# A change to a kernel

A Trainium2 kernel in raw Bass. Each change is traced through the code before it is run; then its result is given, and at the end why.

## The inputs

From the reference program:

~~~python
kernel_name = 'mk_hybrid_d1_jaxref_r8_76cd62'
~~~

The reference program's inputs, by name, type and shape:

~~~text
L0_attn_a_hidden_states: float32 [2, 1024, 512]
L0_attn_a_w_q_down: float32 [512, 192]
L0_attn_a_w_q_up_nope: float32 [192, 4096]
L0_attn_a_w_q_up_rope: float32 [192, 2048]
L0_attn_a_w_kv_down: float32 [512, 64]
L0_attn_a_w_k_rope: float32 [512, 64]
L0_attn_a_w_uk: float32 [4096, 64]
L0_attn_a_w_uv: float32 [4096, 64]
L0_attn_a_w_out: float32 [4096, 512]
L0_attn_b_Wq: float32 [512, 512]
L0_attn_b_Wkv: float32 [512, 256]
L0_attn_b_Wo: float32 [512, 512]
L0_attn_b_bo: float32 [512]
L0_ffn_Wq: float32 [64, 512]
L0_ffn_Wr: float32 [48, 64]
L0_ffn_aux_keys: float32 [128, 64]
L0_ffn_aux_values: float32 [128, 512]
L0_ffn_Wvd: float32 [32, 512]
L0_ffn_Wvu: float32 [512, 32]
L0_ffn_Wu1: float32 [128, 512]
L0_ffn_bu1: float32 [128]
L0_ffn_Wu2: float32 [1, 128]
L0_ffn_bu2: float32 [1]
L0_ffn_gate_w1: float32 []
L0_ffn_gate_bias: float32 []
L0_ffn_log_rel: float32 [128]
~~~

## The kernel

This version passes the check below. Parts that the changes do not touch are left out, as marked.

~~~python
from contextlib import ExitStack
import numpy as np
import concourse.bass as bass
from concourse import mybir
F32 = mybir.dt.float32
BF16 = mybir.dt.bfloat16
ALU = mybir.AluOpType
ACT = mybir.ActivationFunctionType
AX = mybir.AxisListType.X
P = 128
D = 512
KD = D // P
NB = 2
S = 1024
T = NB * S
NT = T // P
TB = S // P
EPS = 1e-5
NEG = -1e30
H = 32
QL = 192
QC = QL // 2
KVL = 64
DN = 128
DR = 64
# ... lines 26 to 28 left out
G = 8
HD = 16
REP = H // G
BOT, RDIM, NSLOT, VB = 64, 48, 128, 32
UH = D // 4
RING_P = 4
LAG = 3
def groups_of(t):
    return [(0, t + 1)] if t < 4 else [(0, 4), (4, t + 1)]
class Shape:
    def __init__(self, heads, tiles_per_chunk, on_act):
        self.heads, self.tpc = heads, tiles_per_chunk
        self.units = [(b, t, h) for b in range(NB) for t in range(TB) for h in range(heads)]
        self.nu = len(self.units)
        self.chunks_per_batch = TB // tiles_per_chunk
        self.nchunk = NB * self.chunks_per_batch
        self.groups = []
        for u, (b, t, h) in enumerate(self.units):
            for j0, j1 in groups_of(t):
                self.groups.append((u, j0, j1, on_act(len(self.groups), u, j0, j1)))
        self.first_group = [next(n for n, g in enumerate(self.groups) if g[0] == u) for u in range(self.nu)]
        self.first_group.append(len(self.groups))
        assert len(self.groups) % 2 == 0
    def chunk_of(self, u):
        b, t, _ = self.units[u]
        return b * self.chunks_per_batch + t // self.tpc
    def last_unit(self, k):
        return (k + 1) * self.tpc * self.heads - 1
    def evacuated(self, n_groups, by_act):
        turn = sum(g[3] == by_act for g in self.groups)
        if n_groups < 0:
            return self.evacuated(n_groups + len(self.groups), by_act) - turn
        return sum(g[3] == by_act for g in self.groups[:n_groups])
def build(nc, io):
    top = ExitStack()
    with top:
        def keep(name, shape, dt=F32):
            return top.enter_context(nc.sbuf_tensor(name, shape, dt))
        X = keep("X", [P, NT, D])
        ident = keep("ident", [P, P])
        ident_b = keep("ident_b", [P, P], BF16)
        causal_b = keep("causal_b", [P, P], BF16)
        consts = dict(X=X, ident=ident, ident_b=ident_b, causal_b=causal_b)
        with ExitStack() as latent:
            kt = {n: latent.enter_context(nc.sbuf_tensor(n, s, F32)) for n, s in (
# ... lines 74 to 81 left out
        with ExitStack() as grouped:
            vtok = grouped.enter_context(nc.sbuf_tensor("vtok", [P, NB * G, TB, HD], F32))
            scratch = (nc.dram_tensor("query_parts", (3, D, T), BF16).ap(),
                       nc.dram_tensor("key_parts", (3, NB * G, HD, S), BF16).ap())
# ... lines 86 to 88 left out
def scope(nc, ctx, tag):
    def sb(name, shape, dt=F32):
        return ctx.enter_context(nc.sbuf_tensor(f"{tag}_{name}", shape, dt))
    def ps(name, shape, dt=F32):
        return ctx.enter_context(nc.psum_tensor(f"{tag}_{name}", shape, dt))
    held = []
    def clear():
        nc.clear_and_free_semaphores(held)
        nc.all_engine_barrier()
    ctx.callback(clear)
    def sem(name):
        held.append(nc.alloc_semaphore(f"{tag}_{name}"))
        return held[-1]
    return sb, ps, sem
class Norm:
    def __init__(self, nc, ctx, tag, X, ident):
        sb, ps, sem = scope(nc, ctx, tag)
        self.X, self.ident = X, ident
# ... lines 107 to 153 left out
def latent_inputs(nc, io, consts, kt):
    X, ident = consts["X"], consts["ident"]
    with ExitStack() as ctx:
        sb, ps, sem = scope(nc, ctx, "li")
# ... lines 158 to 170 left out
        w_loaded = sem("w_loaded")
# ... lines 172 to 180 left out
        block = ctx.enter_context(nc.Block())
        @block.sync
        def _(sp):
            for c in range(4):
                sp.dma_start(X[:, 4 * c:4 * c + 4, :], x_in[:, 4 * c:4 * c + 4, :]).then_inc(x_loaded[c], 16)
            sp.dma_start(cosk[:], io["cos_tok"]).then_inc(table_loaded, 16)
            sp.dma_start(sink[:], io["sin_tok"]).then_inc(table_loaded, 16)
        @block.gpsimd
        def _(pool):
            pool.dma_start(ident[:], io["identity"]).then_inc(const_loaded, 16)
            pool.dma_start(maskf[:], io["causal"]).then_inc(const_loaded, 16)
            pool.dma_start(wqd[:], io["w_q_down"].rearrange("(k p) n -> p k n", p=P)).then_inc(w_loaded, 16)
            pool.dma_start(wkv[:, :, 0:DR], io["w_k_rope"].rearrange("(k p) n -> p k n", p=P)).then_inc(w_loaded, 16)
            pool.dma_start(wkv[:, :, DR:P], io["w_kv_down"].rearrange("(k p) n -> p k n", p=P)).then_inc(w_loaded, 16)
            pool.wait_ge(const_loaded, 32)
            pool.tensor_copy(consts["ident_b"][:], ident[:]).then_inc(consts_cast, 1)
            pool.tensor_copy(consts["causal_b"][:], maskf[:]).then_inc(consts_cast, 1)
        @block.vector
        def _(dve):
# ... lines 200 to 214 left out
            for half, op in ((0, ALU.subtract), (1, ALU.add)):
                dve.wait_ge(prod_ready, 2 + 2 * half)
                to = ktok[:, :, 0:DR].rearrange("p t (q h i) -> p t q h i", q=2, h=2)[:, :, :, half, :]
                a, b = (tmp[:, 2 * half + n].rearrange("p t (q i) -> p t q i", q=2) for n in range(2))
                for q in range(2):
                    last = dve.tensor_tensor(to[:, :, q, :], a[:, :, q, :], b[:, :, q, :], op)
# ... lines 221 to 228 left out
        def _(act):
# ... lines 230 to 251 left out
        def _(pe):
# ... lines 253 to 292 left out
def attention_loop(nc, consts, shape, tag, turns, side):
    X, ident = consts["X"], consts["ident"]
    sh = shape
    NU, NGR, NK = sh.nu, len(sh.groups), sh.nchunk
    CW = sh.tpc * P
    M = P // sh.heads
    with ExitStack() as ctx:
        sb, ps, sem = scope(nc, ctx, tag)
        prob = sb("prob", [P, RING_P, S])
# ... lines 302 to 308 left out
        misc = ps("misc", [P, 2, 512])
        scores_ready = sem("scores_ready")
# ... lines 311 to 314 left out
        prob_ready = sem("prob_ready")
# ... lines 316 to 318 left out
        pv_ready = sem("pv_ready")
        head_out_ready = sem("head_out_ready")
        proj_ready = sem("proj_ready")
        x_added = sem("x_added")
        side.allocate(sb, sem, misc, scores_ready, pv_ready, proj_ready)
        items = list(side.items)
        for k in range(NK):
            at = sh.last_unit(k) + LAG + 1
            items.append((at % NU, "pv", k if at < NU else k - NK))
            for n in range(sh.tpc):
                at = sh.last_unit(k) + LAG + 2 + n
                items.append((at % NU, "proj", k * sh.tpc + n if at < NU else (k - NK) * sh.tpc + n))
        items.sort(key=lambda x: x[0])
# ... lines 332 to 338 left out
        def last_in_bank(item, first, last, draining=False):
            at = len(items) if draining else place(item)
# ... lines 341 to 357 left out
        def run(engine, step, drain):
            for s in range(NU):
                step(0, s, True, False)
            with engine.Fori(1, turns - 1) as i:
                for s in range(NU):
                    step(i, s, False, False)
            for s in range(NU):
                step(turns - 1, s, False, True)
            drain(turns)
        block = ctx.enter_context(nc.Block())
        @block.tensor
        def _(pe):
            side.tensor_setup(pe)
            def scores(i, s, first):
                b, t, h = sh.units[s]
                side.tensor_scores_wait(pe, i, s)
                if not (first and s < 2):
                    pe.wait_ge(exp_done, i * NU + s - 1)
                n = (t + 1) * P
                for c0 in range(0, n, 512):
                    c1 = min(c0 + 512, n)
                    lhsT, rhs = side.score_operands(b, t, h, c0, c1)
                    pe.matmul(score[:, s % 2, c0:c1], lhsT, rhs, start=True, stop=(c1 < n))
                pe.matmul(score[:, s % 2, n - P:n], consts["ident_b"][:], consts["causal_b"][:],
                          start=False, stop=True).then_inc(scores_ready, 1)
            def transposes(i, u):
                uu = u % NU
                pe.wait_ge(prob_ready, i * NU + u + 1)
                for g in range(sh.first_group[uu], sh.first_group[uu + 1]):
                    _, j0, j1, _ = sh.groups[g]
# ... lines 388 to 396 left out
            def pv(i, k, bank):
# ... lines 398 to 404 left out
                for j in range(jn):
                    q0 = max(0, j - c * sh.tpc) * P
                    for h in range(sh.heads):
                        last = pe.matmul(misc[h * M:(h + 1) * M, bank, q0:CW], side.value_operand(b, j, h),
                                         probT[:, kk % 2, h, j, q0:CW], start=(j == 0), stop=(j == jn - 1),
                                         skip_group_check=True)
# ... lines 411 to 446 left out
        def read_out(eng, copy, i, u, by_act):
            uu = u % NU
            k = sh.chunk_of(uu)
            _, t, h = sh.units[uu]
            for g in range(sh.first_group[uu], sh.first_group[uu + 1]):
                _, j0, j1, act_has = sh.groups[g]
# ... lines 453 to 459 left out
                q0 = (t % sh.tpc) * P
# ... lines 461 to 463 left out
        def _(dve):
# ... lines 465 to 467 left out
            def step(i, s, first, last):
# ... lines 469 to 471 left out
                dve.reduce_max(negmax[:, s % RING_P:s % RING_P + 1], score[:, s % 2, 0:n], AX,
                               negate=True).then_inc(negmax_ready, 1)
# ... lines 474 to 487 left out
            def add(i, item):
                n = item[2]
                tile = X[:, n % NT, :]
                dve.wait_ge(proj_ready, i * NT + n + 1)
                if not (isinstance(i, int) and i * NT + n == 0):
                    dve.wait_ge(x_added, i * NT + n)
                bank = place(item) % 2
                dve.tensor_tensor(tile, tile, misc[:, bank, :], ALU.add).then_inc(x_added, 1)
# ... lines 496 to 506 left out
            run(dve, step, drain)
        @block.scalar
        def _(act):
            side.scalar_setup(act)
            def head_copy(i, item):
                k = item[2]
                bank = place(item) % 2
                act.wait_ge(pv_ready, i * NK + k + 1)
                if not (isinstance(i, int) and i == 0 and k < 2):
                    act.wait_ge(proj_ready, i * NT + (k - 1) * sh.tpc)
                act.copy(head_out[:, k % 2, :], misc[:, bank, 0:CW]).then_inc(head_out_ready, 1)
# ... lines 518 to 545 left out
            run(act, step, drain)
        @block.gpsimd
        def _(pool):
            side.gpsimd_setup(pool)
            def normalise(i, u):
# ... lines 551 to 555 left out
                pool.tensor_scalar(prob[:, r, 0:n], prob[:, r, 0:n], rinv[:, r:r + 1], 1.0,
                                   ALU.mult, ALU.mult).then_inc(prob_ready, 1)
# ... lines 558 to 568 left out
        def _(sp):
            side.loads(sp, turns)
class LatentSide:
    for_next = ("nopeT", "fold_q", "rope0", "lat0")
    items = [(1, "rope", 2), (2, "lat", 2), (3, "rope", 3), (4, "lat", 3), (9, "fold_v", 0),
             (9, "nopeT", 0), (10, "nopeT", 1), (16, "fold_q", 0),
             (18, "rope0", 0), (20, "lat0", 0), (22, "rope0", 1), (24, "lat0", 1)]
    def __init__(self, nc, io, consts, kt):
        self.nc, self.io, self.consts, self.kt = nc, io, consts, kt
    def allocate(self, sb, sem, misc, scores_ready, pv_ready, proj_ready):
        self.misc, self.scores_ready = misc, scores_ready
        self.proj_ready = proj_ready
# ... lines 581 to 588 left out
        self.out_w = sb("out_w", [P, D])
# ... lines 590 to 615 left out
    def loads(self, sp, turns):
        io = self.io
        def load_n(pair):
            sp.dma_start(self.w_nope[:], io["w_q_up_nope"].rearrange("(k p) n -> p k n", p=QC)
                         [:, :, bass.ds(pair * 2 * DN, 2 * DN)]).then_inc(self.n_loaded, 16)
            sp.dma_start(self.wuk[:], io["w_uk"][bass.ds(pair * 2 * DN, 2 * DN), :]
                         .rearrange("(h p) r -> p h r", p=P)).then_inc(self.n_loaded, 16)
        def load_r(pair):
# ... lines 624 to 626 left out
            for h in range(2):
                for f in range(2):
                    for q in range(2):
                        sp.dma_start(dst[:, :, h, q, f, :], src[:, :, h, f, q, :]).then_inc(self.r_loaded, 16)
# ... lines 631 to 637 left out
        sp.dma_start(self.cosq[:], io["cos_rows"]).then_inc(self.tables, 16)
        sp.dma_start(self.sinq[:], io["sin_rows"]).then_inc(self.tables, 16)
        load_v(0)
        with sp.Fori(0, turns - 1) as i:
            sp.wait_ge(self.fold_q_ready, i + 1)
            load_n(i + 1)
            sp.wait_ge(self.rope_ready, 4 * i + 4)
            load_r(i + 1)
            sp.wait_ge(self.fold_v_ready, i + 1)
            load_v(i + 1)
    def tensor_setup(self, pe):
        pass
    def vector_setup(self, dve):
        pass
    def scalar_setup(self, act):
        pass
    def gpsimd_setup(self, pool):
        pass
    def gpsimd_step(self, pool, i, s, first, last):
        pass
    def tensor_scores_wait(self, pe, i, s):
        if s % 8 == 0:
            pe.wait_ge(self.q_rope_done, 8 * i + 2 * (s // 8) + 2)
            pe.wait_ge(self.q_lat_done, 8 * i + 2 * (s // 8) + 2)
    def score_operands(self, b, t, h, c0, c1):
        keys = self.kt["k_rl"] if h == 0 else self.kt["k_lr"]
        return self.q[:, h, b * S + t * P:b * S + (t + 1) * P], keys[:, b * S + c0:b * S + c1]
    def tensor_pv_wait(self, pe, i, k):
        pass
    def value_operand(self, b, j, h):
        return self.kt["ktok"][:, b * TB + j, DR:P]
    def tensor_proj_wait(self, pe, i, n):
        if n == 0:
            pe.wait_ge(self.out_w_ready, i + 1)
    def tensor_item(self, pe, i, what, c, bank):
        misc = self.misc
        if what == "nopeT":
            pe.wait_ge(self.n_loaded, 32 * (i + 1) + 32)
            for k in range(2):
                last = pe.transpose(misc[:, bank, k * QC:(k + 1) * QC], self.w_nope[:, k, c * DN:(c + 1) * DN],
                                    self.consts["ident"][0:QC, 0:QC])
            last.then_inc(self.nopeT_ready, 1)
        elif what == "fold_q":
            pe.wait_ge(self.nopeT_read, 2 * (i + 1) + 2)
            for k in range(2):
                for h in range(2):
                    at = k * P + (1 - h) * KVL
                    last = pe.matmul(misc[0:QC, bank, at:at + KVL], self.nopeT[:, h, k, :], self.wuk[:, h, :],
                                     start=True, stop=True)
            last.then_inc(self.fold_q_ready, 1)
        elif what == "fold_v":
            pe.wait_ge(self.v_loaded, 32 * i + 32)
            for h in range(2):
                last = pe.matmul(misc[h * KVL:(h + 1) * KVL, bank, :], self.wuv[:, h, :], self.wo[:, h, :],
                                 start=True, stop=True, skip_group_check=True)
            last.then_inc(self.fold_v_ready, 1)
        else:
            pair, c = self.chunk(i, what, c)
            rope = what.startswith("rope")
# ... lines 697 to 701 left out
            for k in range(2):
                last = pe.matmul(misc[:, bank, :], w[:, k, :], self.kt["cq"][:, k, c * 512:(c + 1) * 512],
                                 start=(k == 0), stop=(k == 1))
            last.then_inc(self.rope_ready if rope else self.lat_ready, 1)
    def vector_item(self, dve, i, what, c, bank):
        if not what.startswith("rope"):
            return
        pair, c = self.chunk(i, what, c)
        n = pair * 4 + c
        first = isinstance(n, int) and n == 0
        if first:
            dve.wait_ge(self.tables, 32)
        else:
            dve.wait_ge(self.q_rope_done, 2 * n)
        dve.wait_ge(self.rope_ready, n + 1)
        cc = c % 2
        dve.tensor_tensor(self.cosine[:], self.misc[:, bank, :], self.cosq[:, cc * 512:(cc + 1) * 512], ALU.mult)\
           .then_inc(self.cosine_ready, 1)
        dve.stream_shuffle(self.partner[:], self.misc[:, bank, :], [(r + 16) % 32 for r in range(32)])\
           .then_inc(self.partner_ready, 1)
    def gpsimd_item(self, pool, i, what, c):
        if not what.startswith("rope"):
            return
        pair, c = self.chunk(i, what, c)
        n = pair * 4 + c
        cc = c % 2
        pool.wait_ge(self.partner_ready, n + 1)
        if isinstance(n, int) and n == 0:
            pool.wait_ge(self.tables, 32)
        pool.tensor_tensor(self.partner[:], self.partner[:], self.sinq[:, cc * 512:(cc + 1) * 512], ALU.mult)\
            .then_inc(self.sine_done, 1)
        pool.wait_ge(self.sine_done, n + 1)
        pool.wait_ge(self.cosine_ready, n + 1)
        self.wait_q_free(pool, pair, c)
        for h in range(2):
            rows = slice(h * DR, (h + 1) * DR)
            pool.tensor_tensor(self.q[rows, h, c * 512:(c + 1) * 512], self.cosine[rows, :], self.partner[rows, :],
                               ALU.add).then_inc(self.q_rope_done, 1)
        pool.wait_ge(self.q_rope_done, 2 * n + 2)
    def wait_q_free(self, eng, pair, c):
        if not (isinstance(pair, int) and pair == 0):
            eng.wait_ge(self.scores_ready, pair * 32 - 32 + 16 * (c // 2) + 16)
    def scalar_item(self, act, i, what, c, bank):
        misc = self.misc
        if what == "nopeT":
            n = (i + 1) * 2 + c
            act.wait_ge(self.nopeT_ready, n + 1)
            if not (isinstance(i, int) and i == -1):
                act.wait_ge(self.fold_q_ready, i + 1)
            act.copy(self.nopeT[:, c].rearrange("p k n -> p (k n)"), misc[:, bank, 0:2 * QC]).then_inc(
                self.nopeT_read, 1)
        elif what == "fold_q":
            act.wait_ge(self.fold_q_ready, i + 2)
            if not (isinstance(i, int) and i == -1):
                act.wait_ge(self.lat_ready, 4 * i + 4)
            act.copy(self.w_lat[:], misc[0:QC, bank, 0:2 * P].rearrange("p (k n) -> p k n", k=2)).then_inc(
                self.w_lat_ready, 1)
        elif what == "fold_v":
            act.wait_ge(self.fold_v_ready, i + 1)
            if not (isinstance(i, int) and i == 0):
                act.wait_ge(self.proj_ready, i * NT)
            act.copy(self.out_w[:], misc[:, bank, :]).then_inc(self.out_w_ready, 1)
        elif what.startswith("lat"):
            pair, c = self.chunk(i, what, c)
            n = pair * 4 + c
            act.wait_ge(self.lat_ready, n + 1)
            self.wait_q_free(act, pair, c)
            for h in range(2):
                rows = slice((1 - h) * KVL, (2 - h) * KVL)
                act.mul(self.q[rows, h, c * 512:(c + 1) * 512], misc[rows, bank, :], SCALE_A)\
                    .then_inc(self.q_lat_done, 1)
# ... lines 773 to 860 stand in the diff
        sb, ps, sem = scope(nc, ctx, "gi")
        norm = Norm(nc, ctx, "gi", consts["X"], consts["ident"])
        wq = sb("wq", [P, KD, D])
        wk = sb("wk", [P, KD, P])
        wv = sb("wv", [P, KD, P])
        bo = sb("bo", [P, D])
        parts = sb("parts", [P, 2, 3, 512], BF16)
        rest = sb("rest", [P, 2, 512])
        pv = ps("pv", [P, 2, 512])
        pq = ps("pq", [P, 4, 512])
        w_loaded, v_ready, v_read = sem("w_loaded"), sem("v_ready"), sem("v_read")
        q_ready, high_ready, rest_ready, mid_ready, low_ready = (
            sem("q_ready"), sem("high_ready"), sem("rest_ready"), sem("mid_ready"), sem("low_ready"))
        stored = [sem("stored_even"), sem("stored_odd")]
        bias_added = sem("bias_added")
        NQ = 5 * 4
        block = ctx.enter_context(nc.Block())
        @block.sync
        def _(sp):
            sp.dma_start(wq[:], io["b_Wq"].rearrange("(k p) n -> p k n", p=P)).then_inc(w_loaded, 16)
            wkv = io["b_Wkv"].rearrange("(k p) (g two d) -> p k g two d", p=P, two=2, d=HD)
            for k in range(KD):
                for n, w in enumerate((wk, wv)):
                    sp.dma_start(w[:, k, :].rearrange("p (g d) -> p g d", d=HD), wkv[:, k, :, n, :])\
                        .then_inc(w_loaded, 16)
            sp.dma_start(bo[:], io["b_bo"].partition_broadcast(P)).then_inc(w_loaded, 16)
            for n in range(NQ):
                c, m = divmod(n, 5)
                sp.wait_ge(low_ready, n + 1)
                cols = slice(c * 512, (c + 1) * 512)
                b, part = divmod(c, 2)
                for s in range(3):
                    dst = q3[s, m * P:(m + 1) * P, cols] if m < 4 else (
                        k3[s].rearrange("(g b) d t -> b g d t", b=NB)[b, :, :, part * 512:(part + 1) * 512])
                    sp.dma_start(dst, parts[:, n % 2, s]).then_inc(stored[n % 2], 16)
            for s in stored:
                sp.wait_ge(s, 48 * (NQ // 2))
        @block.vector
        def _(dve):
            norm.vector_stats(dve)
            def split(n):
                dve.wait_ge(high_ready, n + 1)
                if n >= 2:
                    dve.wait_ge(low_ready, n - 1)
                dve.scalar_tensor_tensor(rest[:, n % 2], pq[:, n % 4], 0.25 if n % 5 < 4 else 1.0,
                                         parts[:, n % 2, 0], ALU.mult, ALU.subtract).then_inc(rest_ready, 1)
            def values(t):
                dve.wait_ge(v_ready, t + 1)
                to = vtok[:].rearrange("p (g b) t d -> p b t g d", b=NB)[:, t // TB, t % TB]
                dve.tensor_copy(to, pv[:, t % 2, 0:P].rearrange("p (g d) -> p g d", d=HD)).then_inc(v_read, 1)
            dve.wait_ge(w_loaded, 160)
            for t in range(NT):
                norm.vector_h(dve, t)
                if t >= 2:
                    values(t - 2)
                if t % 4 == 1 and t > 4:
                    for m in range(5):
                        split((t // 4 - 1) * 5 + m)
            values(NT - 2)
            values(NT - 1)
            for m in range(5):
                split(15 + m)
            for t in range(NT):
                dve.wait_ge(norm.s_h, NT)
                dve.tensor_tensor(consts["X"][:, t, :], consts["X"][:, t, :], bo[:], ALU.add).then_inc(bias_added, 1)
        @block.scalar
        def _(act):
# ... lines 928 to 933 left out
            def mid(n):
                act.wait_ge(rest_ready, n + 1)
                act.copy(parts[:, n % 2, 1], rest[:, n % 2]).then_inc(mid_ready, 1)
# ... lines 937 to 946 left out
        @block.gpsimd
        def _(pool):
            for n in range(NQ):
                pool.wait_ge(mid_ready, n + 1)
                pool.tensor_tensor(parts[:, n % 2, 2], rest[:, n % 2], parts[:, n % 2, 1],
                                   ALU.subtract).then_inc(low_ready, 1)
        @block.tensor
        def _(pe):
            def values(t):
                pe.wait_ge(norm.s_hT, t + 1)
                if t >= 2:
                    pe.wait_ge(v_read, t - 1)
                for k in range(KD):
                    last = pe.matmul(pv[:, t % 2, 0:P], norm.hT[:, k, t * P:(t + 1) * P], wv[:, k, :],
                                     start=(k == 0), stop=(k == KD - 1))
                last.then_inc(v_ready, 1)
            def project(c):
                for m in range(5):
                    n = 5 * c + m
                    if n >= 4:
                        pe.wait_ge(rest_ready, n - 3)
                    for k in range(KD):
                        w = wq[:, k, m * P:(m + 1) * P] if m < 4 else wk[:, k, :]
                        last = pe.matmul(pq[:, n % 4, :], w, norm.hT[:, k, c * 512:(c + 1) * 512],
                                         start=(k == 0), stop=(k == KD - 1))
                    last.then_inc(q_ready, 1)
            pe.wait_ge(w_loaded, 160)
            for t in range(NT):
                norm.tensor_transpose(pe, t)
                if t >= 1:
                    values(t - 1)
                if t % 4 == 1 and t > 4:
                    project(t // 4 - 1)
            values(NT - 1)
            project(3)
def memory_weights(nc, io, consts, mem):
    ident = consts["ident"]
    with ExitStack() as ctx:
        sb, ps, sem = scope(nc, ctx, "mw")
# ... lines 986 to 995 left out
        bank = ps("bank", [P, 2, 512])
        loaded, made, read = sem("loaded"), sem("made"), sem("read")
        block = ctx.enter_context(nc.Block())
        NLOAD = 14
        @block.sync
        def _(sp):
            for to, of in ((raw["Wq"][:], io["f_Wq"]), (raw["Wr"][:], io["f_Wr"]), (raw["keys"][:], io["f_aux_keys"]),
                           (raw["vals"][:], io["f_aux_values"]), (raw["Wvd"][:], io["f_Wvd"]),
                           (raw["Wvu"][:], io["f_Wvu"].rearrange("(k p) v -> p k v", p=P)), (raw["Wu1"][:], io["f_Wu1"]),
                           (mem["logit_bias"][:, 0:P], io["f_log_rel"].partition_broadcast(P)),
                           (mem["logit_bias"][:, P:2 * P], io["f_log_rel"].partition_broadcast(P)),
                           (mem["logit_bias"][:, 2 * P:], io["f_bu1"].partition_broadcast(P)),
                           (mem["u2"][:], io["f_Wu2"].rearrange("a n -> (a n)").partition_broadcast(P)),
                           (mem["bu2"][:], io["f_bu2"].partition_broadcast(P)),
                           (mem["gw1"][:], io["f_gate_w1"].partition_broadcast(P)),
                           (mem["gbias"][:], io["f_gate_bias"].partition_broadcast(P))):
                sp.dma_start(to, of).then_inc(loaded, 16)
        def turned(dst, of, rows):
            return lambda pe, b: pe.transpose(bank[0:of.shape[-1], b, dst:dst + rows], of, ident[0:rows, 0:rows])
        def product(out, lhsT, rhs_, start=True, stop=True):
            return lambda pe, b: pe.matmul(out(b), lhsT, rhs_, start=start, stop=stop)
# ... lines 1017 to 1047 left out
        def _(pe):
            pe.wait_ge(loaded, 16 * NLOAD)
            for n, (mms, _) in enumerate(stages):
                before = max(needs.get(n, 0), n - 2)
                if n >= 2:
                    pe.wait_ge(read, reads[before])
                for mm in mms:
                    last = mm(pe, n % 2)
                last.then_inc(made, 1)
        @block.vector
        def _(dve):
            for n, (_, outs) in enumerate(stages):
                dve.wait_ge(made, n + 1)
                for dst, src, scale in outs:
                    dve.tensor_scalar(dst, src(n % 2), scale, None, ALU.mult).then_inc(read, 1)
def memory_block(nc, io, consts, mem, tag, out):
    X, ident = consts["X"], consts["ident"]
    with ExitStack() as ctx:
        sb, ps, sem = scope(nc, ctx, tag)
# ... lines 1067 to 1094 left out
        block = ctx.enter_context(nc.Block())
        @block.vector
        def _(dve):
# ... lines 1098 to 1107 left out
            dve.tensor_scalar(u, v3, 1.0, None, ALU.add).then_inc(ln_in, 1)
            link(dve.tensor_tensor(shift, norm.mv[:, :, 0], norm.rstd[:], ALU.mult))
            link(dve.tensor_scalar(shift, shift, -1.0, None, ALU.mult))
            dve.tensor_scalar(gain[:], norm.rstd[:], 1.0, None, ALU.add).then_inc(gain_ready, 1)
# ... lines 1112 to 1122 left out
            dve.reduce_sum(mean[:, 0:1], lv, AX).then_inc(mean_in, 1)
            def read_logits(t):
                dve.wait_ge(lg_ready, t + 1)
                dve.tensor_tensor(logits[:, t, :], plog[:, t % 2, 0:3 * P], mem["logit_bias"][:],
                                  ALU.add).then_inc(lg_read, 1)
# ... lines 1128 to 1191 left out
        def _(act):
# ... lines 1193 to 1195 left out
            def weights(c):
                for t in range(4 * c, 4 * c + 4):
                    act.wait_ge(nm_ready, c + 1)
                    if c >= 2:
                        act.wait_ge(wT_ready, c - 1)
                    act.activation(weight[:, c % 2, t % 4, :], chosen[:, c % 2, t % 4, :], ACT.Exp,
                                   bias=negmax[:, t:t + 1], accum_out=wsum[:, t:t + 1]).then_inc(w_ready, 1)
# ... lines 1203 to 1221 left out
        def _(pool):
            pool.memset(ones[:], 1.0 / T).then_inc(ones_ready, 1)
            pool.wait_ge(gain_ready, 1)
            for t in range(NT):
                pool.wait_ge(norm.s_h, t + 1)
                pool.tensor_scalar(X[:, t, :], X[:, t, :], gain[:, t:t + 1], small[:, 23, t:t + 1],
                                   ALU.mult, ALU.add).then_inc(normed_added, 1)
        @block.tensor
        def _(pe):
# ... lines 1231 to 1264 left out
        def _(sp):
            if out is not None:
                o = out.rearrange("b (t p) d -> p (b t) d", p=P)
                for c in range(4):
                    sp.wait_ge(x_ready, 4 * c + 4)
                    sp.dma_start(o[:, 4 * c:4 * c + 4, :], X[:, 4 * c:4 * c + 4, :]).then_inc(stored, 16)
                sp.wait_ge(stored, 64)
# ... lines 1272 to 1279 left out
def _tables():
# ... lines 1281 to 1289 left out
    def rows(low, high):
# ... lines 1291 to 1295 left out
def kernel(**inputs):
# ... lines 1297 to 1301 left out
    arrays, io = {}, {}
    given = {short: _np.atleast_1d(_np.ascontiguousarray(inputs[name])) for name, short in _NAMES.items()}
    for short, a in {**given, **_tables()}.items():
        arrays[f"in_{short}"] = a
        io[short] = nc.dram_tensor(f"in_{short}", a.shape, _mybir.dt.from_np(a.dtype), kind="ExternalInput").ap()
    io["out"] = nc.dram_tensor("out_dram", (NB, S, D), _mybir.dt.float32, kind="ExternalOutput").ap()
# ... lines 1308 to 1310 left out
~~~

## The check

Each version is built for the chip and then run in the instruction-level simulator with its race detector on. The run must end, and the outputs must be finite and agree with the reference within bounds. A version can fail by a data race, a semaphore race, a deadlock, NaN or inf, wrong values, a read of memory that it has not written, or a refusal by the build. The simulator fills memory that was never written with NaN and refuses most reads of bytes that still belong to an earlier tile.

## Change 1, to the kernel above

~~~diff
--- before.py
+++ after.py
@@ -773,88 +773,314 @@
 def latent_attention(nc, io, consts, kt):
     shape = Shape(2, 4, lambda n, u, j0, j1: n % 2 == 1)
     attention_loop(nc, consts, shape, "la", PAIRS, LatentSide(nc, io, consts, kt))
-class GroupedSide:
-    for_next = ()
-    items = []
-    def __init__(self, nc, io, consts, vtok, scratch):
-        self.nc, self.io, self.consts, self.vtok, self.scratch = nc, io, consts, vtok, scratch
-    def allocate(self, sb, sem, misc, scores_ready, pv_ready, proj_ready):
-        self.scores_ready, self.pv_ready, self.proj_ready = scores_ready, pv_ready, proj_ready
-        self.q = sb("q", [96, NB, REP, S], BF16)
-        self.k = sb("k", [96, NB, S], BF16)
-        self.v = sb("v", [P, NT, 32])
-        self.out_w = sb("out_w", [P, D])
-        self.qk_loaded = [sem("qk_loaded0"), sem("qk_loaded1")]
-        self.w_loaded, self.zeroed, self.v_ready = sem("w_loaded"), sem("zeroed"), sem("v_ready")
-    def loads(self, sp, turns):
-        q3, k3 = self.scratch
-        def load_qk(g, b):
-            for n, (qp, kp) in enumerate(((0, 0), (0, 1), (0, 2), (1, 0), (1, 1), (2, 0))):
-                rows = slice(n * HD, (n + 1) * HD)
+class Grouped:
+    CW = 512
+    CT = CW // P
+    LAGQ = 2
+    RING_Q = 4
+MAXIMA = [(t, h, half) for t in range(TB) for h in range(REP) for half in range(1 if t < 4 else 2)]
+QUADS = [(c, j) for c in range(S // Grouped.CW) for j in range(Grouped.CT * (c + 1))]
+def maxima_at(z):
+    bounds = [len(MAXIMA) * x // 9 for x in range(10)]
+    return range(bounds[z], bounds[z + 1]) if z < 9 else range(0)
+def grouped_attention(nc, io, consts, vtok, scratch):
+    X, ident_b, causal_b = consts["X"], consts["ident_b"], consts["causal_b"]
+    q3, k3 = scratch
+    g = Grouped
+    NQ, NM, CT, CW = len(QUADS), len(MAXIMA), g.CT, g.CW
+    NP2 = NQ * REP
+    RB = 3
+    assert NM % 2 == 0 and NP2 % RB == 0 and NQ % g.RING_Q == 0
+    with ExitStack() as ctx:
+        sb, ps, sem = scope(nc, ctx, "ga")
+        q1, q2 = (sb(f"q{n}", [99, NB, REP, S], BF16) for n in (1, 2))
+        k1, k2 = (sb(f"k{n}", [99, NB, S], BF16) for n in (1, 2))
+        v = sb("v", [P, NB, TB, 32])
+        out_w = sb("out_w", [P, NB, D])
+        prob = sb("prob", [P, g.RING_Q, REP, CW])
+        mx = sb("mx", [P, REP, TB])
+        mx_far = sb("mx_far", [P, REP, TB // 2])
+        neg_rest = sb("neg_rest", [P, REP * TB])
+        neg_parts = sb("neg_parts", [P, 3, REP * TB], BF16)
+        neg_rows = sb("neg_rows", [3 * REP * TB, P], BF16)
+        sums = sb("sums", [P, CW])
+        inverse = sb("inverse", [P, CW])
+        heads = sb("heads", [P, 2, CW])
+        share = sb("share", [P, 2, D])
+        s1 = ps("s1", [P, 2, 512])
+        s2 = ps("s2", [P, RB, 512])
+        ov = ps("ov", [P, 2, 512])
+        op = ps("op", [P, 512])
+        loaded1, loaded2, w_loaded = ([sem(f"{n}{b}") for b in range(NB)] for n in ("loaded1_", "loaded2_", "w_loaded"))
+        zeroed, v_ready = sem("zeroed"), sem("v_ready")
+        s1_ready, s1_read, mx_step = sem("s1_ready"), sem("s1_read"), sem("mx_step")
+        neg_turned, neg_copied, neg_placed = sem("neg_turned"), sem("neg_copied"), sem("neg_placed")
+        s2_ready, prob_ready, pv_done = sem("s2_ready"), sem("prob_ready"), sem("pv_done")
+        sums_ready, inverse_ready, heads_ready = sem("sums_ready"), sem("inverse_ready"), sem("heads_ready")
+        proj_ready, share_ready, x_added = sem("proj_ready"), sem("share_ready"), sem("x_added")
+        def run(engine, body):
+            body(0, True, False)
+            with engine.Fori(1, G - 1) as i:
+                body(i, False, False)
+            body(G - 1, False, True)
+        def projections_at(z):
+            if 3 <= z < 3 + CT:
+                return 1, z - 3
+            if 7 <= z < 7 + CT:
+                return 0, z - 7
+            return None
+        block = ctx.enter_context(nc.Block())
+        @block.sync
+        def _(sp):
+            def load(q, k, i, b, landed):
                 cols = slice(b * S, (b + 1) * S)
-                sp.dma_start(self.q[rows, b], q3[qp, bass.ds(g * REP * HD, REP * HD), cols]
-                             .rearrange("(h d) t -> d h t", d=HD)).then_inc(self.qk_loaded[b], 16)
-                sp.dma_start(self.k[rows, b], k3[kp, bass.ds(b * G + g, 1)].rearrange("a d t -> (a d) t"))\
-                    .then_inc(self.qk_loaded[b], 16)
-        def load_w(g):
-            for h in range(REP):
-                sp.dma_start(self.out_w[32 * h:32 * h + HD, :],
-                             self.io["b_Wo"][bass.ds(g * REP * HD + h * HD, HD), :]).then_inc(self.w_loaded, 16)
-        load_qk(0, 0)
-        load_qk(0, 1)
-        sp.wait_ge(self.zeroed, 2)
-        load_w(0)
-        with sp.Fori(1, turns) as i:
-            sp.wait_ge(self.scores_ready, (i - 1) * 64 + 32)
-            load_qk(i, 0)
-            sp.wait_ge(self.scores_ready, i * 64)
-            load_qk(i, 1)
-            sp.wait_ge(self.proj_ready, i * NT)
-            load_w(i)
-    def tensor_setup(self, pe):
-        pass
-    def vector_setup(self, dve):
-        pass
-    def scalar_setup(self, act):
-        pass
-    def copy_values(self, pool, g, b):
-        pool.tensor_copy(self.v[:, b * TB:(b + 1) * TB, 0:HD],
-                         self.vtok[:, bass.ds(b * G + g, 1)].rearrange("p a t d -> p (a t) d")).then_inc(self.v_ready, 1)
-    def gpsimd_setup(self, pool):
-        pool.memset(self.out_w[:], 0.0).then_inc(self.zeroed, 1)
-        pool.memset(self.v[:], 0.0).then_inc(self.zeroed, 1)
-        pool.wait_ge(self.zeroed, 2)
-        self.copy_values(pool, 0, 0)
-    def gpsimd_step(self, pool, i, s, first, last):
-        if s == 8:
-            if not first:
-                pool.wait_ge(self.pv_ready, i * 8)
-            self.copy_values(pool, i, 1)
-        if s == 40 and not last:
-            pool.wait_ge(self.pv_ready, i * 8 + 4)
-            self.copy_values(pool, i + 1, 0)
-    def tensor_scores_wait(self, pe, i, s):
-        if s % 32 == 0:
-            pe.wait_ge(self.qk_loaded[s // 32], 192 * i + 192)
-    def score_operands(self, b, t, h, c0, c1):
-        return self.q[:, b, h, t * P:(t + 1) * P], self.k[:, b, c0:c1]
-    def tensor_pv_wait(self, pe, i, k):
-        if k in (0, 4):
-            pe.wait_ge(self.v_ready, 2 * i + 1 + k // 4)
-    def value_operand(self, b, j, h):
-        return self.v[:, b * TB + j, :]
-    def tensor_proj_wait(self, pe, i, n):
-        if n == 0:
-            pe.wait_ge(self.w_loaded, 64 * i + 64)
-    def vector_item(self, dve, i, what, c, bank):
-        pass
-    def gpsimd_item(self, pool, i, what, c):
-        pass
-    def scalar_item(self, act, i, what, c, bank):
-        pass
-def grouped_attention(nc, io, consts, vtok, scratch):
-    shape = Shape(REP, 2, lambda n, u, j0, j1: n % 4 != 0)
-    attention_loop(nc, consts, shape, "ga", G, GroupedSide(nc, io, consts, vtok, scratch))
+                for n, (qp, kp) in enumerate(((0, 0), (0, 1), (0, 2), (1, 0), (1, 1), (2, 0))):
+                    rows = slice(n * HD, (n + 1) * HD)
+                    sp.dma_start(q[rows, b], q3[qp, bass.ds(i * REP * HD, REP * HD), cols]
+                                 .rearrange("(h d) t -> d h t", d=HD)).then_inc(landed, 16)
+                    sp.dma_start(k[rows, b], k3[kp, bass.ds(b * G + i, 1)].rearrange("a d t -> (a d) t"))\
+                        .then_inc(landed, 16)
+            def load_w(i, b):
+                for h in range(REP):
+                    sp.dma_start(out_w[32 * h:32 * h + HD, b, :],
+                                 io["b_Wo"][bass.ds((i * REP + h) * HD, HD), :]).then_inc(w_loaded[b], 16)
+            load(q1, k1, 0, 0, loaded1[0])
+            load(q1, k1, 0, 1, loaded1[1])
+            load(q2, k2, 0, 0, loaded2[0])
+            load(q2, k2, 0, 1, loaded2[1])
+            sp.wait_ge(zeroed, 3)
+            load_w(0, 0)
+            load_w(0, 1)
+            with sp.Fori(0, G - 1) as i:
+                for b in range(NB):
+                    sp.wait_ge(s1_ready, 2 * NM * i + NM * (b + 1))
+                    load(q1, k1, i + 1, b, loaded1[b])
+                for b in range(NB):
+                    sp.wait_ge(s2_ready, 2 * NP2 * i + NP2 * (b + 1))
+                    load(q2, k2, i + 1, b, loaded2[b])
+                    sp.wait_ge(proj_ready, NT * i + TB * (b + 1))
+                    load_w(i + 1, b)
+        @block.gpsimd
+        def _(pool):
+            def values(i, b):
+                pool.tensor_copy(v[:, b, :, 0:HD], vtok[:, bass.ds(b * G + i, 1)]
+                                 .rearrange("p a t d -> p (a t) d")).then_inc(v_ready, 1)
+            pool.memset(out_w[:], 0.0).then_inc(zeroed, 1)
+            pool.wait_ge(zeroed, 1)
+            pool.memset(v[:], 1.0).then_inc(zeroed, 1)
+            pool.wait_ge(zeroed, 2)
+            pool.memset(k2[96:99], 1.0).then_inc(zeroed, 1)
+            pool.wait_ge(zeroed, 3)
+            values(0, 0)
+            def add_share(i, b, back, tile):
+                x = (4 * i + 2 * b - back) * CT + tile
+                bb, c = (b, 0) if back == 0 else (1 - b, 1)
+                at = bb * TB + c * CT + tile
+                pool.wait_ge(share_ready, x + 1)
+                if not (isinstance(x, int) and x == 0):
+                    pool.wait_ge(x_added, x)
+                pool.tensor_tensor(X[:, at, :], X[:, at, :], share[:, tile % 2, :], ALU.add).then_inc(x_added, 1)
+            def body(i, first, last):
+                for b in range(NB):
+                    for z in range(NQ):
+                        at = projections_at(z)
+                        if at and not (first and b == 0 and at[0] == 1):
+                            add_share(i, b, *at)
+                        if z == 4 and not (last and b == 1):
+                            if not (first and b == 0):
+                                pool.wait_ge(pv_done, (2 * i + b) * NQ)
+                            values(i + b, 1 - b)
+            run(pool, body)
+            for tile in range(CT):
+                add_share(G, 0, 1, tile)
+        @block.vector
+        def _(dve):
+            def maximum(n, p, b):
+                t, h, half = MAXIMA[p]
+                to = mx_far[:, h, t - 4:t - 3] if half else mx[:, h, t:t + 1]
+                cols = min(512, (t + 1) * P) if not half else (t - 3) * P
+                dve.wait_ge(s1_ready, n * NM + p + 1)
+                dve.reduce_max(to, s1[:, p % 2, 0:cols], AX).then_inc(s1_read, 1)
+            def negate(n):
+                flat = mx[:].rearrange("p h t -> p (h t)")
+                dve.wait_ge(s1_read, n * (NM + 1) + NM)
+                dve.tensor_tensor(mx[:, :, 4:8], mx[:, :, 4:8], mx_far[:], ALU.max).then_inc(s1_read, 1)
+                dve.wait_ge(s1_read, (n + 1) * (NM + 1))
+                dve.tensor_scalar(neg_parts[:, 0], flat, -1.0, None, ALU.mult).then_inc(mx_step, 1)
+                dve.wait_ge(mx_step, 4 * n + 1)
+                dve.scalar_tensor_tensor(neg_rest[:], flat, -1.0, neg_parts[:, 0], ALU.mult, ALU.subtract)\
+                   .then_inc(mx_step, 1)
+                dve.wait_ge(mx_step, 4 * n + 2)
+                dve.tensor_copy(neg_parts[:, 1], neg_rest[:]).then_inc(mx_step, 1)
+                dve.wait_ge(mx_step, 4 * n + 3)
+                dve.tensor_tensor(neg_parts[:, 2], neg_rest[:], neg_parts[:, 1], ALU.subtract).then_inc(mx_step, 1)
+            def divide_chunk(i, b, back):
+                c = back
+                k = 4 * i + 2 * b - back
+                dve.wait_ge(pv_done, (2 * i + b) * NQ + (CT if back == 0 else 0))
+                if not (isinstance(k, int) and k == 0):
+                    dve.wait_ge(heads_ready, k)
+                dve.stream_shuffle(sums[:], ov[:, c, :], [16 + r % 16 for r in range(32)]).then_inc(sums_ready, 1)
+                dve.wait_ge(sums_ready, k + 1)
+                dve.reciprocal(inverse[:], sums[:]).then_inc(inverse_ready, 1)
+                dve.wait_ge(inverse_ready, k + 1)
+                if not (isinstance(k, int) and k < 2):
+                    dve.wait_ge(proj_ready, (k - 1) * CT)
+                dve.tensor_tensor(heads[:, c, :], ov[:, c, :], inverse[:], ALU.mult).then_inc(heads_ready, 1)
+            for p in range(NM):
+                maximum(0, p, 0)
+            negate(0)
+            def body(i, first, last):
+                for b in range(NB):
+                    n = 2 * i + b
+                    for z in range(NQ):
+                        if not (last and b == 1):
+                            for p in maxima_at(z):
+                                if p == 0:
+                                    dve.wait_ge(neg_turned, n + 1)
+                                maximum(n + 1, p, 1 - b)
+                            if z == 9:
+                                negate(n + 1)
+                        if z == 2 and not (first and b == 0):
+                            divide_chunk(i, b, 1)
+                        if z == 6:
+                            divide_chunk(i, b, 0)
+            run(dve, body)
+            divide_chunk(G, 0, 1)
+        @block.scalar
+        def _(act):
+            def weights(i, b, z):
+                c, j = QUADS[z]
+                q0 = max(0, j - CT * c) * P
+                n = 2 * i + b
+                if not (isinstance(n, int) and n == 0 and z < g.RING_Q):
+                    act.wait_ge(pv_done, n * NQ + z - g.RING_Q + 1)
+                for h in range(REP):
+                    p = z * REP + h
+                    act.wait_ge(s2_ready, n * NP2 + p + 1)
+                    act.activation(prob[:, z % g.RING_Q, h, q0:CW], s2[:, p % RB, q0:CW], ACT.Exp)\
+                       .then_inc(prob_ready, 1)
+            def copy_share(i, b, back, tile):
+                x = (4 * i + 2 * b - back) * CT + tile
+                act.wait_ge(proj_ready, x + 1)
+                if not (isinstance(x, int) and x < 2):
+                    act.wait_ge(x_added, x - 1)
+                act.copy(share[:, tile % 2, :], op[:]).then_inc(share_ready, 1)
+            def place_maxima(n, b):
+                act.wait_ge(neg_turned, n + 1)
+                if not (isinstance(n, int) and n == 0):
+                    act.wait_ge(neg_placed, 48 * n)
+                act.copy(neg_rows[:], s1[0:3 * REP * TB, 0, 0:P // 2].bitcast(BF16)).then_inc(neg_copied, 1)
+                act.wait_ge(neg_copied, n + 1)
+                if not (isinstance(n, int) and n < 2):
+                    act.wait_ge(s2_ready, (n - 1) * NP2)
+                for s in range(3):
+                    act.dma_start(q2[96 + s:97 + s, b].rearrange("a h (t n) -> a (h t) n", n=P),
+                                  neg_rows[s * REP * TB:(s + 1) * REP * TB, :]).then_inc(neg_placed, 16)
+            place_maxima(0, 0)
+            def body(i, first, last):
+                for b in range(NB):
+                    for z in range(NQ):
+                        weights(i, b, z)
+                        at = projections_at(z)
+                        if at and not (first and b == 0 and at[0] == 1):
+                            copy_share(i, b, *at)
+                        if z == 10 and not (last and b == 1):
+                            place_maxima(2 * i + b + 1, 1 - b)
+            run(act, body)
+            for tile in range(CT):
+                copy_share(G, 0, 1, tile)
+        @block.tensor
+        def _(pe):
+            def scores_for_maximum(n, p, b):
+                t, h, half = MAXIMA[p]
+                if not (isinstance(n, int) and n == 0 and p < 2):
+                    pe.wait_ge(s1_read, n * (NM + 1) + p - 1)
+                if p == 0 and not (isinstance(n, int) and n == 0):
+                    pe.wait_ge(neg_copied, n)
+                c0, c1 = (512, (t + 1) * P) if half else (0, min(512, (t + 1) * P))
+                diagonal = c1 == (t + 1) * P
+                last = pe.matmul(s1[:, p % 2, 0:c1 - c0], q1[0:96, b, h, t * P:(t + 1) * P], k1[0:96, b, c0:c1],
+                                 start=True, stop=not diagonal)
+                if diagonal:
+                    last = pe.matmul(s1[:, p % 2, c1 - c0 - P:c1 - c0], ident_b[:], causal_b[:],
+                                     start=False, stop=True)
+                last.then_inc(s1_ready, 1)
+            def turn_maxima(n):
+                pe.wait_ge(mx_step, 4 * n + 4)
+                pe.transpose(s1[0:3 * REP * TB, 0, 0:P // 2].bitcast(BF16),
+                             neg_parts[:].rearrange("p s x -> p (s x)"), ident_b[:]).then_inc(neg_turned, 1)
+            def scores(i, b, z, h):
+                c, j = QUADS[z]
+                q0 = max(0, j - CT * c) * P
+                n, p = 2 * i + b, z * REP + h
+                if p == 0:
+                    pe.wait_ge(loaded2[b], 192 * (i + 1))
+                    pe.wait_ge(neg_placed, 48 * (n + 1))
+                if not (isinstance(n, int) and n == 0 and p < RB):
+                    pe.wait_ge(prob_ready, n * NP2 + p - RB + 1)
+                diagonal = j >= CT * c
+                last = pe.matmul(s2[:, p % RB, q0:CW], k2[:, b, j * P:(j + 1) * P],
+                                 q2[:, b, h, c * CW + q0:(c + 1) * CW], start=True, stop=not diagonal)
+                if diagonal:
+                    last = pe.matmul(s2[:, p % RB, q0:q0 + P], causal_b[:], ident_b[:], start=False, stop=True)
+                last.then_inc(s2_ready, 1)
+            def product(i, b, z):
+                c, j = QUADS[z]
+                q0 = max(0, j - CT * c) * P
+                n = 2 * i + b
+                pe.wait_ge(prob_ready, n * NP2 + (z + 1) * REP)
+                if z == 0:
+                    pe.wait_ge(v_ready, n + 1)
+                if j == 0 and not (isinstance(n, int) and n == 0):
+                    pe.wait_ge(heads_ready, 2 * n + c - 1)
+                for h in range(REP):
+                    last = pe.matmul(ov[32 * h:32 * h + 32, c, q0:CW], v[:, b, j, :],
+                                     prob[:, z % g.RING_Q, h, q0:CW], start=(j == 0), stop=(j == CT * (c + 1) - 1),
+                                     skip_group_check=True)
+                last.then_inc(pv_done, 1)
+            def project(i, b, back, tile):
+                k = 4 * i + 2 * b - back
+                x = k * CT + tile
+                bb, c = (b, 0) if back == 0 else (1 - b, 1)
+                if tile == 0:
+                    pe.wait_ge(heads_ready, k + 1)
+                    if c == 0:
+                        pe.wait_ge(w_loaded[bb], 64 * (i + 1))
+                if not (isinstance(x, int) and x == 0):
+                    pe.wait_ge(share_ready, x)
+                pe.matmul(op[:], heads[:, c, tile * P:(tile + 1) * P], out_w[:, bb, :], start=True, stop=True)\
+                  .then_inc(proj_ready, 1)
+            pe.wait_ge(zeroed, 3)
+            pe.wait_ge(loaded1[0], 192)
+            for p in range(NM):
+                scores_for_maximum(0, p, 0)
+            turn_maxima(0)
+            def body(i, first, last):
+                for b in range(NB):
+                    n = 2 * i + b
+                    for z in range(NQ):
+                        ahead = list(maxima_at(z)) if not (last and b == 1) else []
+                        for h in range(REP):
+                            scores(i, b, z, h)
+                            for p in ahead[len(ahead) * h // REP:len(ahead) * (h + 1) // REP]:
+                                if p == 0:
+                                    pe.wait_ge(loaded1[1 - b], 192 * (i + b + 1))
+                                scores_for_maximum(n + 1, p, 1 - b)
+                        if z == 10 and not (last and b == 1):
+                            turn_maxima(n + 1)
+                        if z >= g.LAGQ:
+                            product(i, b, z - g.LAGQ)
+                        elif not (first and b == 0):
+                            product(i if b else i - 1, 1 - b, z - g.LAGQ + NQ)
+                        at = projections_at(z)
+                        if at and not (first and b == 0 and at[0] == 1):
+                            project(i, b, *at)
+            run(pe, body)
+            for z in range(g.LAGQ):
+                product(G - 1, 1, z - g.LAGQ + NQ)
+            for tile in range(CT):
+                project(G, 0, 1, tile)
 def grouped_inputs(nc, io, consts, vtok, scratch):
     q3, k3 = scratch
     with ExitStack() as ctx:
~~~

### Trace

1. The hunk, in order.
 - It deletes `GroupedSide` and the generic call. `attention_loop` remains for `latent_attention`.
 - It adds `Grouped`, `MAXIMA`, `QUADS`, `maxima_at`.
 - It adds SBUF tensors q1/q2, k1/k2, v, out_w, prob, mx, neg_*, sums, inverse, heads, share, and PSUM s1 (2 banks), s2 (3), ov (2), op (1).
 - It adds new programs for SP, Pool, DVE, ACT and PE, with their own semaphores.

2. Constants. `QUADS` has 4 + 8 = 12 entries, so NQ = 12. `MAXIMA` has 16 + 32 = 48, so NM = 48; NP2 = 48. 48 % 2, 48 % 3 and 12 % 4 are all 0, so the assert holds. PSUM is 2+3+2+1 = 8 banks, exactly the partition. SBUF: q1/q2 32 KiB, k1/k2 8, prob 32, X 32, vtok 8, the rest of the new tensors under 20; far below 208 KiB.

3. First reads. Does every K row of the score matmul have a writer? `k2[:, b, ...]` spans 99 rows: 0..95 come from `load`, 96..98 from `pool.memset(k2[96:99], 1.0)`, and PE first does `pe.wait_ge(zeroed, 3)`. `q2` rows 96..98 come from the three ACT DMAs, awaited by `pe.wait_ge(neg_placed, 48 * (n + 1))`. `q1[0:96]` and `k1[0:96]` never touch rows 96..98. `v` is memset to 1.0 before `values`; `out_w` is zeroed before `load_w`, since SP waits `zeroed` 3. All covered.

4. Maxima ring. `scores_for_maximum(n, p)` waits s1_read ≥ 49n + p − 1. DVE increments 48 times plus one for the far merge, 49 per n. For n = 0, p = 2 the wait is 1, so p = 0 has been read. For n = 1, p = 0 the wait is 48: all prior maxima read. For n = 1, p = 1 it is 49. Bank 0 was last held by the transpose; `pe.wait_ge(neg_copied, n)` at p = 0 orders PE after ACT's copy. Bank p % 2 keeps PE and DVE apart.

5. Are mx and neg_parts overwritten too early? In body n, maximum(n+1, 0) waits neg_turned ≥ n+1, after the transpose n, which itself waited mx_step 4n+4. The chain inside `negate` waits 4n+1, 4n+2, 4n+3 before each dependent read, needed because the Trainium skill (VectorE) says the DRAIN does not make a same-engine read-after-write safe. `mx` merging waits 49n+48, then 49(n+1). Closed.

6. Transpose legality. neg_parts is [128, 96] bf16, the output [96, 128] bf16 lies in 64 fp32 columns of s1 bank 0. The Trainium skill (PSUM) has transposes write the input dtype, with unit step and even count landing correctly. ACT may read PSUM bf16. It writes neg_rows, row s·32 + h·8 + t; the DMA destination `a h (t n) -> a (h t) n` has the same order. Shapes [1,32,128] against [32,128] have equal elements; the existing `k3` store pairs [8,16,512] with [128,512].

7. place_maxima rings. For n = 1 the neg_rows overwrite waits neg_placed 48. For n = 2 the q2 overwrite waits s2_ready 48, all of batch 0, which used the same b. In general batch n−2 ends at 48(n−1). The next three increments begin only after the previous 48 arrived, so no wait is met by foreign increments.

8. Score and prob rings. PE waits prob_ready 48n + p − 2, so exponential p−3 has finished reading bank p % 3. ACT waits pv_done 12n + z − 3, so product z−4 is done with slot z % 4; at n = 1, z = 0 that is 9, product 8, the last user of slot 0. PE does product z−4 in slot z−2, before ACT needs it. The product waits prob_ready 48n + 4(z+1), its four heads.

9. Mask orientation. s2 is [key, query]; `causal_b.T @ ident` gives the transposed mask, at q0, where j's diagonal lies. In s1 the mask keeps the old order. Columns below q0 are never computed, exponentiated or multiplied.

10. ov. Each head writes its own 32-partition quadrant; start at j = 0 covers all 512 columns. Chunk c of batch n waits heads_ready 2n + c − 1: n = 1, c = 0 waits 1 (chunk k = 0 divided), c = 1 waits 2 (k = 1). DVE reads one chunk's bank while PE writes the other. v columns 16..31 are ones, so rows 16..31 of each quadrant hold sums; the shuffle spreads them. Their quotient is 1 and meets zero rows of out_w. `heads` uses one PSUM input only.

11. Projection. k = 2(2i+b) + c and x = 4k + tile run without gaps. PE waits heads_ready k+1 and share_ready x; ACT waits proj_ready x+1 and x_added x−1; Pool waits share_ready x+1 and x_added x. heads[c] is rewritten after proj_ready 4(k−1), all tiles of k−2. After the loop, k = 31 with x 124..127 is done by every engine.

12. Loads. SP in trip i waits s1_ready 96i+48 and 96i+96, then s2_ready 96i+48, proj_ready 16i+8, s2_ready 96i+96, proj_ready 16i+16. These free q1, q2 and out_w per b. PE needs loaded1[0] ≥ 192(i+2) in body (i,1): SP's previous trip ended on proj_ready 16i, reached at slot 6 of body (i,0). loaded2[1] for group i+1 is issued at the end of body (i,1), a batch ahead of use. No cycle. Each semaphore is consumed by PE before its next burst is issued.

13. Engine cycles. Slot 10: PE does scores, turn, product, project; ACT does weights, copy_share, place_maxima. Turn waits only for DVE's negate at z = 9, whose maxima ended in PE slot 8. DVE's divide at z = 6 needs pv_done 12n+4, from PE slot 5; project at z = 7 follows. At z = 2 the divide needs pv_done 12n, from slot 1; project is at z = 3. Weights 11 waits product 7, issued in slot 9. Pool's values at z = 4 waits pv_done 12n, also slot 1, and supplies v_ready n+2 long before body n+1 slot 2. No engine waits for a later instruction of a waiting peer.

14. Last trip. The `last and b == 1` guards drop the maxima, negate, turn, place_maxima and values together on all five engines. The tail products 10 and 11 of batch 15 feed pv_done 192, which `divide_chunk(G, 0, 1)` awaits.

15. Numerics. The subtracted maximum is split into three bf16 parts, so scores end near or below zero; every sum includes a weight near one, so the reciprocal is finite.

16. Weighing. No fault was found. The riskiest access is s1 bank 0, shared by maxima, the bf16 transpose and ACT's copy; it closes by `pe.wait_ge(neg_copied, n)`. Residual doubt lies in builder acceptance of the bitcast PSUM operand. The forecast is a pass.

Verdict before the run: it passes the check (chance of passing: 83 in 100).

### Result

The version passed the check.

## Why change 1 passed

A near version failed with a data race:

~~~text
RaceCondition: Single-core race (core 0)
READ(ga_k2) without proper synchronization with prior op WRITE(ga_k2) which is Pool instruction #756, but this READ is only synchronized with Pool instructions through #753.
Prior Instruction I-6590 :  PL Memset wait:S[ga_zeroed]>=2 out=[dt.bfloat16@ga_k2_set+196608:[[2048, 3], [1, 2048]]] mode=Const constant=16256  update:S[ga_zeroed]++1
Current Instruction I-9108 :  PE Matmult wait:S[ga_neg_placed]>=48 out=[dt.float32@ga_s2_set:[[1536, 128], [1, 512]]] in=[dt.bfloat16@ga_q2_set:[[8192, 99], [1, 512]], dt.bfloat16@ga_k2_set:[[2048, 99], [1, 128]]] start_tensor_calc=True stop_tensor_calc=False tile_size=(128, 128) tile_position=(0, 0) 
~~~

From that version to this one:

~~~diff
--- before.py
+++ after.py
@@ -1052,4 +1052,5 @@
                 pe.matmul(op[:], heads[:, c, tile * P:(tile + 1) * P], out_w[:, bb, :], start=True, stop=True)\
                   .then_inc(proj_ready, 1)
+            pe.wait_ge(zeroed, 3)
             pe.wait_ge(loaded1[0], 192)
             for p in range(NM):
~~~

The place that could most easily break is the first score matmul. It reads `k2[:, b, j * P:(j + 1) * P]` over 99 partitions, and rows 96 to 98 come only from `pool.memset(k2[96:99], 1.0)`, which raises `zeroed` to 3. The added `pe.wait_ge(zeroed, 3)` puts that memset before every PE instruction of this block.

The near version lacks that line, and its message names the pair: the memset, waiting `S[ga_zeroed]>=2`, and a matmul whose `ga_k2` operand spans 99 partitions. The waits left before that matmul do not carry the memset. `loaded2[b]` at 192 counts loads that SP issues before its own `sp.wait_ge(zeroed, 3)`, and they fill only rows 0 to 95. `neg_placed` comes from ACT's DMAs into `q2`. PE's `v_ready` wait would carry it, since Pool copies values after its own wait for 3, but the first product stands in slot 2, behind slot 0's scores.

The rule comes from the message and the code: PE's read needs a wait that carries Pool's memset. The Trainium skill's overview agrees that engines run in parallel and synchronise only through semaphores. The other rings close as printed: `s1_read`, `prob_ready`, `pv_done`, `heads_ready` and `share_ready` each guard reuse. A chip run is not run.

The trace in hindsight. The forecast was right. Step 3 decided it: it ties rows 96 to 98 to the memset and to PE's wait for 3, the pair the near run names. Step 14 is false in "together on all five engines": the `last and b == 1` guards stand on four, Pool, DVE, ACT and PE; SP has none and stops through `sp.Fori(0, G - 1)`. Step 11's "by every engine" is loose in the same way: SP has no part in k = 31 after the loop. The other counts recount correctly: 48 maxima, 12 quads, 8 banks, 49 increments of `s1_read` per batch, 192 products. Step 16 ranked `s1` bank 0 as riskiest; the near run shows `k2`'s ones rows to be a place that does break. The pass settles its doubt about the bitcast PSUM operand for this build and simulator. Step 15's "weight near one" follows from the printed code: the same `load` fills `q1`, `k1` and `q2`, `k2`, so the subtracted maximum is taken from the same scores up to rounding.

To carry over. When a change lets one engine fill constant rows of an operand whose other rows arrive by DMA, check that a wait of the reader before the read carries that fill, since waits for the other rows' loads need not carry it.
